# Moving one more head pair from the first attention phase to the second: new split constants, K/V slot map, streamed set, piece ring size, pair orders and the slot reused for up-projection weights

A Trainium2 kernel in raw Bass for eight cores, reviewed for correctness before it was run.

## The reference

~~~python
import numpy as np
import jax
import jax.numpy as jnp
def _softmax(x, axis=-1):
    return jax.nn.softmax(x, axis=axis)
def _gelu(x):
    return jax.nn.gelu(x, approximate=True)
def _silu(x):
    return jax.nn.silu(x)
def _sigmoid(x):
    return jax.nn.sigmoid(x)
def _layernorm(x, axis=-1, eps=1e-5):
    m = jnp.mean(x, axis=axis, keepdims=True)
    v = jnp.var(x, axis=axis, keepdims=True)
    return (x - m) / jnp.sqrt(v + eps)
def _scatter_add(tgt, idx, src, axis=0):
    return tgt.at[idx].add(src)
def _segment_sum(src, seg, n):
    return jax.ops.segment_sum(src, seg, n)
kernel_name = 'mk_seq_postln_d1_jaxref_1024_42c891'
def setup_inputs(seed: int = 0):
    np.random.seed(seed)
    _w = jnp.asarray
    def _L0_attn_setup():
        import jax, jax.numpy as jnp
        import numpy as np
        D_MODEL = 1024
        NUM_HEADS = 16
        HEAD_DIM = D_MODEL // NUM_HEADS
        B, L = (2, 2048)
        key = jax.random.key(seed)
        k1, k2, k3 = jax.random.split(key, 3)
        x = jax.random.normal(k1, (B, L, D_MODEL), dtype=jnp.float32)
        w_qkv = jax.random.normal(k2, (D_MODEL, 3 * D_MODEL), dtype=jnp.float32) / np.sqrt(D_MODEL)
        w_out = jax.random.normal(k3, (D_MODEL, D_MODEL), dtype=jnp.float32) / np.sqrt(D_MODEL)
        return {'x': x, 'w_qkv': w_qkv, 'w_out': w_out}
    _L0_attn_in = _L0_attn_setup()
    def _L0_ffn_setup():
        import jax, jax.numpy as jnp
        import numpy as np
        EPS = 1e-08
        def _ternary_linear(x, w):
            alpha = jnp.mean(jnp.abs(w))
            w_t = jnp.sign(w) * (jnp.abs(w) > 0.5 * alpha).astype(w.dtype)
            w_q = w + jax.lax.stop_gradient(w_t - w)
            d = x.shape[-1]
            rms = jnp.sqrt(jnp.sum(x * x, axis=-1, keepdims=True)) / jnp.sqrt(jnp.asarray(d, x.dtype))
            x_norm = x / (rms + EPS)
            return jnp.einsum('bsd,fd->bsf', x_norm, w_q)
        key = jax.random.key(seed)
        k1, k2, k3 = jax.random.split(key, 3)
        d_model, d_ff = (1024, 4096)
        B, S = (4, 4096)
        x = jax.random.normal(k1, (B, S, d_model), dtype=jnp.float32)
        w_up = jax.random.normal(k2, (d_ff, d_model), dtype=jnp.float32) * 0.02
        w_down = jax.random.normal(k3, (d_model, d_ff), dtype=jnp.float32) * 0.02
        return {'x': x, 'w_up': w_up, 'w_down': w_down}
    _L0_ffn_in = _L0_ffn_setup()
    _d = {
        "L0_attn_x": _L0_attn_in["x"],
        "L0_attn_w_qkv": _L0_attn_in["w_qkv"],
        "L0_attn_w_out": _L0_attn_in["w_out"],
        "L0_ffn_w_up": _L0_ffn_in["w_up"],
        "L0_ffn_w_down": _L0_ffn_in["w_down"],
    }
    _x0 = _d["L0_attn_x"]
    _d["L0_attn_x"] = jax.random.normal(jax.random.fold_in(jax.random.key(seed), 1), (8, 4096, 1024), dtype=_x0.dtype)
    del _x0
    return _d
def reference(L0_attn_x, L0_attn_w_qkv, L0_attn_w_out, L0_ffn_w_up, L0_ffn_w_down):
    def _L0_attn_ref(x, w_qkv, w_out):
        import jax, jax.numpy as jnp
        import numpy as np
        D_MODEL = 1024
        NUM_HEADS = 16
        HEAD_DIM = D_MODEL // NUM_HEADS
        B, L = (2, 2048)
        Bx, Lx, _ = x.shape
        qkv = (x @ w_qkv).reshape(Bx, Lx, 3, NUM_HEADS, HEAD_DIM)
        q = jnp.transpose(qkv[:, :, 0], (0, 2, 1, 3))
        k = jnp.transpose(qkv[:, :, 1], (0, 2, 1, 3))
        v = jnp.transpose(qkv[:, :, 2], (0, 2, 1, 3))
        scores = jnp.einsum('bhqd,bhkd->bhqk', q, k) / np.sqrt(HEAD_DIM).astype(np.float32)
        causal = jnp.triu(jnp.ones((Lx, Lx), dtype=bool), k=1)
        scores = jnp.where(causal, jnp.finfo(scores.dtype).min, scores)
        attn = jax.nn.softmax(scores, axis=-1)
        out = jnp.einsum('bhqk,bhkd->bhqd', attn, v)
        out = jnp.transpose(out, (0, 2, 1, 3)).reshape(Bx, Lx, D_MODEL)
        return out @ w_out
    def _L0_ffn_ref(x, w_up, w_down):
        import jax, jax.numpy as jnp
        import numpy as np
        EPS = 1e-08
        def _ternary_linear(x, w):
            alpha = jnp.mean(jnp.abs(w))
            w_t = jnp.sign(w) * (jnp.abs(w) > 0.5 * alpha).astype(w.dtype)
            w_q = w + jax.lax.stop_gradient(w_t - w)
            d = x.shape[-1]
            rms = jnp.sqrt(jnp.sum(x * x, axis=-1, keepdims=True)) / jnp.sqrt(jnp.asarray(d, x.dtype))
            x_norm = x / (rms + EPS)
            return jnp.einsum('bsd,fd->bsf', x_norm, w_q)
        h = jax.nn.gelu(_ternary_linear(x, w_up), approximate=False)
        return _ternary_linear(h, w_down)
    x = L0_attn_x
    x = _layernorm(x + _L0_attn_ref(x, L0_attn_w_qkv, L0_attn_w_out), axis=-1)
    x = _layernorm(x + _L0_ffn_ref(x, L0_ffn_w_up, L0_ffn_w_down), axis=-1)
    return x
~~~

## The kernel before

This version passed the check below.

~~~python
from collections import deque
from contextlib import ExitStack
import ml_dtypes
import numpy as np
import concourse.bass as bass
import concourse.mybir as mybir
from concourse.bass_utils import run_bass_kernel_spmd
F32 = mybir.dt.float32
BF16 = mybir.dt.bfloat16
FP8 = mybir.dt.float8e4
AF = mybir.ActivationFunctionType
ALU = mybir.AluOpType
AX = mybir.AxisListType
S = 4096
D = 1024
H = 16
FF = 4096
NP = 8
NCH = 8
NT = 32
NFB = 32
G1 = 4
G2 = NP - G1
EPS_LN = 1e-5
EPS_RMS = 1e-8
NSLOT = 3
KV_SLOT = {0: 0, 1: 1, 2: 2, 3: 0, 6: 1, 7: 2}
STREAM = (4, 5)
NKV = 7
W_ORDER = [0, 1, 2, 4, 3, 5, 6, 7]
ORDER2 = [4, 6, 5, 7]
UP_SLOT = 0
MM512, MM256, MM128 = 216.0, 112.0, 58.0
QKV_NS = 16 * MM512 + 32 * MM128
class Lane:
    def __init__(self, name):
        self.name = name
        self.items = []
        self.count = 0
        self.passed = {}
    def after(self, *tokens):
        for tok in tokens:
            if tok is not None and self.passed.get(tok[0], 0) < tok[1]:
                self.passed[tok[0]] = tok[1]
                self.items.append(["wait", tok, None, None])
    def put(self, op, *args, **kw):
        self.items.append([op, args, kw, None])
    def done(self):
        self.count += 1
        self.items[-1][3] = (self.name, 1)
        return (self.name, self.count)
    def dma(self, ring, out, in_):
        sem, val = ring.take()
        self.items.append(["dma_start", (out, in_), {}, (sem, 16)])
        return (sem, val)
    def play(self, ops, wait_ge, sems):
        for op, args, kw, inc in self.items:
            if op == "wait":
                wait_ge(sems[args[0]], args[1])
            else:
                ins = ops[op](*args, **kw)
                if inc is not None:
                    ins.then_inc(sems[inc[0]], inc[1])
class Ring:
    def __init__(self, name, size):
        self.names = [f"q_{name}{i}" for i in range(size)]
        self.n = 0
    def take(self):
        k, turn = self.n % len(self.names), self.n // len(self.names) + 1
        self.n += 1
        return (self.names[k], 16 * turn)
    def newest(self):
        size = len(self.names)
        return [(self.names[k], 16 * ((self.n - 1 - k) // size + 1))
                for k in range(min(size, self.n))]
class Banks:
    def __init__(self, tensors):
        self.tensors = tensors
        self.free = [None] * len(tensors)
        self.order = deque(range(len(tensors)))
    def take(self):
        k = self.order.popleft()
        return k, self.tensors[k]
    def give(self, k, token):
        self.free[k] = token
        self.order.append(k)
class Work:
    def __init__(self):
        self.gens = deque()
        self.credit = 0.0
        self.done = 0.0
        self.total = 0.0
        self.later = []
    def add(self, *gens):
        self.gens.extend(gens)
    def left(self):
        return max(self.total - self.done, 0.0)
    def defer(self, pieces, fn):
        self.later.append([pieces, fn])
    def tick(self, n=1):
        for item in self.later:
            item[0] -= n
        due = [fn for left, fn in self.later if left <= 0]
        self.later = [item for item in self.later if item[0] > 0]
        for fn in due:
            fn()
    def step(self):
        while self.gens:
            try:
                cost = next(self.gens[0])
                self.done += cost
                self.tick()
                return cost
            except StopIteration:
                self.gens.popleft()
        return None
    def pull(self, ns):
        self.credit += ns
        while self.credit > 0:
            cost = self.step()
            if cost is None:
                self.credit = 0.0
                return
            self.credit -= cost
    def finish(self):
        while self.step() is not None:
            pass
        while self.later:
            self.tick()
        self.credit = 0.0
def woven(main, every, *small):
    small = deque(small)
    for n, cost in enumerate(main):
        yield cost
        if n % every == every - 1 and small:
            yield from small.popleft()
    for gen in small:
        yield from gen
def build_program():
    nc = bass.Bass("TRN2", target_bir_lowering=False)
    x_h = nc.dram_tensor("x", [S, D], F32, kind="ExternalInput")
    xt_h = nc.dram_tensor("xt", [NCH, 128, 8 * 512], F32, kind="ExternalInput")
    wqkv_h = nc.dram_tensor("w_qkv", [NP, 3, 128, 1024], F32,
                            kind="ExternalInput")
    wout_h = nc.dram_tensor("w_out", [D, D], F32, kind="ExternalInput")
    wup_h = nc.dram_tensor("w_up", [NFB, 128, 1024], F32, kind="ExternalInput")
    wdn_h = nc.dram_tensor("w_down", [NFB, 128, 1024], F32,
                           kind="ExternalInput")
    out_h = nc.dram_tensor("out", [S, D], F32, kind="ExternalOutput")
    att_h = nc.dram_tensor("att_s", [S, 128 * G1], BF16)
    q_h = nc.dram_tensor("q_s", [G2, 128, S], BF16)
    kv_h = nc.dram_tensor("kv_s", [len(STREAM), NCH, 128, 1032], BF16)
    wup8_h = nc.dram_tensor("wup8_s", [128, NFB * 1024], FP8)
    wdn8_h = nc.dram_tensor("wdn8_s", [128, NFB * 1024], FP8)
    bf = ml_dtypes.bfloat16
    idn_h = nc.inline_tensor(np.eye(128, dtype=bf), "idn")
    tri_h = nc.inline_tensor(np.triu(np.ones((128, 128), np.float32)).astype(bf),
                             "tri")
    blk_np = np.zeros((128, 128), np.float32)
    blk_np[0:64, 0:64] = 1.0
    blk_np[64:128, 64:128] = 1.0
    blk_h = nc.inline_tensor(blk_np.astype(bf), "blk")
    o64_h = nc.inline_tensor(np.full((128, 128), 1.0 / 64.0, np.float32)
                             .astype(bf), "o64")
    onef_h = nc.inline_tensor(np.ones((128, 128), np.float32), "onef")
    pw_h = nc.inline_tensor(np.tile(np.array([[0.5, -0.5, -1.0]],
                                             np.float32), (128, 1)), "pw")
    ctx = ExitStack()
    def sb(stack, name, shape, dtype):
        return stack.enter_context(nc.sbuf_tensor(name, shape, dtype))
    idn = sb(ctx, "idn_s", [128, 128], BF16)
    tri = sb(ctx, "tri_s", [128, 128], BF16)
    blk = sb(ctx, "blk_s", [128, 128], BF16)
    o64 = sb(ctx, "o64_s", [128, 128], BF16)
    onef = sb(ctx, "onef_s", [128, 128], F32)
    pw = sb(ctx, "pw_s", [128, 3], F32)
    def power(k, n):
        return bass.AP(pw, k, [[3, 128], [0, n]])
    aas = sb(ctx, "aas", [128, 128], F32)
    thr = sb(ctx, "thr", [128, 8], F32)
    bias = sb(ctx, "bias", [128, 64], F32)
    nrm = sb(ctx, "nrm", [128, 4, 4], F32)
    nrb = sb(ctx, "nrb", [128, 4, 2], BF16)
    kmx = sb(ctx, "kmx", [128, 64], F32)
    rec = sb(ctx, "rec", [128, 2, 8], F32)
    st = sb(ctx, "st", [128, 4, 20], F32)
    st2 = sb(ctx, "st2", [128, 4, 16], F32)
    rr = sb(ctx, "rr", [128, 2, 8], F32)
    kt = sb(ctx, "kt", [128, NSLOT, S], BF16)
    vs = sb(ctx, "vs", [128, NSLOT, NT, 130], BF16)
    kv = sb(ctx, "kv", [128, NKV, 1032], BF16)
    NPB = 5
    pb = sb(ctx, "pb", [128, NPB, 2, 512], BF16)
    qs = sb(ctx, "qs", [128, 2, G2, 512], BF16)
    atto = sb(ctx, "atto", [128, 4, D], BF16)
    one = ExitStack()
    xT = sb(one, "xT", [128, NCH, 8, 512], BF16)
    qt = sb(one, "qt", [128, 2, S], BF16)
    wq = sb(one, "wq", [128, 2, 3, 8, 128], BF16)
    wr = sb(one, "wr", [128, 3, 1024], F32)
    wneg = sb(one, "wneg", [128, 1024], BF16)
    wter = sb(one, "wter", [128, 2, 1024], FP8)
    qst = sb(one, "qst", [128, 2, 512], BF16)
    sqb = sb(one, "sqb", [128, 2, 512], BF16)
    ast = sb(one, "ast", [128, 2, 4, 128], BF16)
    one.close()
    two = ExitStack()
    wo = sb(two, "wo", [128, 8, D], BF16)
    wupa = sb(two, "wupa", [128, 16, 8, 128], FP8)
    wdn8 = sb(two, "wdn8", [128, NFB, 1024], FP8)
    hT = sb(two, "hT", [128, NFB, 256], BF16)
    aT = sb(two, "aT", [128, 8, 512], BF16)
    xnT = sb(two, "xnT", [128, 8, 256], BF16)
    yb = sb(two, "yb", [128, 4, D], F32)
    xn = sb(two, "xn", [128, 2, D], BF16)
    acc = sb(two, "acc", [128, 512], F32)
    hsq = sb(two, "hsq", [128, 512], F32)
    kt8 = kt.bitcast(FP8)
    vs8 = vs.bitcast(FP8)
    def wup_block(fb, ch):
        if fb < 16:
            return wupa[:, fb, ch, :]
        if fb < 24:
            return bass.AP(kt8, 2 * UP_SLOT * S + 1024 * (fb - 16) + 128 * ch,
                           [[2 * NSLOT * S, 128], [1, 128]])
        return bass.AP(vs8, 2 * UP_SLOT * NT * 130 + 1024 * (fb - 24)
                       + 128 * ch, [[2 * NSLOT * NT * 130, 128], [1, 128]])
    sc = [ctx.enter_context(nc.psum_tensor(f"sc{i}", [128, 2, 512], F32))
          for i in range(2)]
    pv = ctx.enter_context(nc.psum_tensor("pv", [128, 2, 512], F32))
    mm = [ctx.enter_context(nc.psum_tensor(f"mm{i}", [128, 512], F32))
          for i in range(2)]
    mmb = [m.bitcast(BF16) for m in mm]
    banks = Banks(mm)
    T, V, A, G, Y = (Lane(n) for n in ("t", "v", "a", "g", "y"))
    rings = {n: Ring(n, k) for n, k in dict(
        c=1, x=16, wq=6, qst=2, ast=2, wr=3, wter=2, qs=2, att=1, wo=2,
        w8=8, xr=4, out=4, kvs=2, kv=NKV).items()}
    for dst, src in ((idn, idn_h), (tri, tri_h), (blk, blk_h), (o64, o64_h),
                     (onef, onef_h), (pw, pw_h)):
        ctok = Y.dma(rings["c"], dst[:], src[:])
    w_tok, x_tok, w_last = {}, {}, {}
    def load_w(n, *parts):
        p = W_ORDER[n]
        if n >= 2:
            G.after(w_last[W_ORDER[n - 2]])
        for part in parts:
            w_tok[p, part] = G.dma(
                rings["wq"], wq[:, n % 2, part],
                wqkv_h[p, part].rearrange("p (c n) -> p c n", n=128))
    def load_x(c, half):
        x_tok[c, half] = G.dma(
            rings["x"], xT[:, c, 4 * half:4 * half + 4],
            xt_h[c, :, 2048 * half:2048 * half + 2048]
            .rearrange("p (c n) -> p c n", n=512))
    load_w(0, 1)
    load_x(0, 0)
    load_x(0, 1)
    load_w(0, 0, 2)
    load_w(1, 1, 0, 2)
    for c in range(1, NCH):
        for half in range(2):
            load_x(c, half)
    V.put("memset", bass.AP(kv, 576, [[NKV * 1032, 128], [1032, NKV],
                                      [65, 8]]), 1.0)
    V.put("memset", bass.AP(vs, 64, [[NSLOT * NT * 130, 128],
                                     [65, NSLOT * NT * 2]]), 1.0)
    ones_tok = V.done()
    q_tok, k_tok, v_tok, b_tok, qs_tok = {}, {}, {}, {}, {}
    att_end = {}
    kv_free = {}
    def evict(k, tq, out, in_, *more):
        V.after(tq, *more)
        V.put("tensor_copy", out, in_)
        tok = V.done()
        banks.give(k, tok)
        return tok
    def qkv(p, c):
        n = W_ORDER.index(p)
        w = wq[:, n % 2]
        if p in STREAM:
            ki = rings["kvs"].n % 2
            kdst = kv[:, ki, 0:512]
            vdst = bass.AP(kv, 1032 * ki + 512,
                           [[NKV * 1032, 128], [130, 4], [65, 2], [1, 64]])
            k_busy, v_busy = [kvs_free[ki], ksq_done[ki]], [kvs_free[ki]]
        else:
            slot = KV_SLOT[p]
            kdst = kt[:, slot, 512 * c:512 * c + 512]
            vdst = bass.AP(vs, (slot * NT + 4 * c) * 130,
                           [[NSLOT * NT * 130, 128], [130, 4], [65, 2],
                            [1, 64]])
            k_busy = v_busy = [kv_free.get(slot)]
        def gemm(part):
            k, bank = banks.take()
            T.after(w_tok[p, part], banks.free[k])
            for ch in range(8):
                T.after(x_tok[c, ch // 4])
                T.put("matmul", bank[:], w[:, part, ch, :], xT[:, c, ch, :],
                      start=(ch == 0), stop=(ch == 7))
                if ch % 2 and ch < 7:
                    yield 2 * MM512
            gemm_out.append((k, bank, T.done()))
        gemm_out = []
        yield from gemm(1)
        k, bank, tq = gemm_out.pop()
        k_tok[p, c] = evict(k, tq, kdst, bank[:], *k_busy)
        G.after(k_tok[p, c], nrm_free[0])
        G.put("tensor_tensor", sqb[:, 0], kdst, kdst, ALU.mult)
        sk = G.done()
        if p in STREAM:
            ksq_done[ki] = sk
        work.defer(6, lambda: norm(p, c, 0, sk))
        yield 2 * MM512
        yield from gemm(0)
        k, bank, tq = gemm_out.pop()
        if p < G1:
            qdst = qt[:, p % 2, 512 * c:512 * c + 512]
            q_tok[p, c] = evict(k, tq, qdst, bank[:], att_end.get(p - 2))
        else:
            i = rings["qst"].n % 2
            qdst = qst[:, i]
            q_tok[p, c] = evict(k, tq, qdst, bank[:], qst_free[i],
                                qsq_done[i])
            Y.after(q_tok[p, c])
            qs_tok[p, c] = Y.dma(rings["qst"],
                                 q_h[p - G1, :, 512 * c:512 * c + 512], qdst)
        G.after(q_tok[p, c], nrm_free[1])
        G.put("tensor_tensor", sqb[:, 1], qdst, qdst, ALU.mult)
        sq = G.done()
        if p >= G1:
            qst_free[i] = qs_tok[p, c]
            qsq_done[i] = sq
        work.defer(6, lambda: norm(p, c, 1, sq))
        yield 2 * MM512
        k, bank = banks.take()
        T.after(w_tok[p, 2], banks.free[k])
        for t4 in range(4):
            for ch in range(8):
                T.put("matmul", bank[:, 128 * t4:128 * t4 + 128],
                      xT[:, c, ch, 128 * t4:128 * t4 + 128],
                      w[:, 2, ch, :], start=(ch == 0), stop=(ch == 7))
            if t4 < 3:
                yield 8 * MM128
        tq = T.done()
        if c == NCH - 1:
            w_last[p] = tq
            if n + 2 < NP:
                load_w(n + 2, 1, 0, 2)
        v_tok[p, c] = evict(
            k, tq, vdst, bank[:].rearrange("p (t h e) -> p t h e", t=4, e=64),
            ones_tok, *v_busy)
        if p in STREAM:
            Y.after(k_tok[p, c], v_tok[p, c])
            kvs_tok[p, c] = kvs_free[ki] = Y.dma(
                rings["kvs"], kv_h[STREAM.index(p), c], kv[:, ki])
        yield 8 * MM128
        if p == W_ORDER[-1]:
            free_xT(c, tq)
    def norm(p, c, which, sq):
        i = (W_ORDER.index(p) * NCH + c) % 4
        if W_ORDER.index(p) < 2:
            i = 2 * (c % 2) + W_ORDER.index(p)
        col = p * NCH + c
        k, bank = banks.take()
        T.after(sq, banks.free[k], ctok)
        T.put("matmul", bank[:], blk[:], sqb[:, which], start=True, stop=True)
        tq = nrm_free[which] = T.done()
        V.after(tq, nrm_read.get(i))
        V.put("reduce_max", nrm[:, i, which:which + 1], bank[:], axis=AX.X)
        tok = V.done()
        banks.give(k, tok)
        V.after(tok)
        if which == 0:
            if c == 0:
                V.put("tensor_copy", kmx[:, col:col + 1], nrm[:, i, 0:1])
            else:
                V.put("tensor_max", kmx[:, col:col + 1],
                      kmx[:, col - 1:col], nrm[:, i, 0:1])
            V.after(V.done())
            return
        V.put("tensor_mul", nrb[:, i, 0:1], nrm[:, i, 1:2],
              kmx[:, col:col + 1])
        both = V.done()
        work.defer(4, lambda: bound(p, c, i, both))
    def bound(p, c, i, both):
        col = p * NCH + c
        k, bank = banks.take()
        T.after(both, banks.free[k])
        T.put("matmul", bank[:, 0:1], o64[:], nrb[:, i, 0:1], start=True,
              stop=True)
        V.after(T.done())
        V.put("tensor_copy", nrm[:, i, 2:3], bank[:, 0:1])
        tok = V.done()
        banks.give(k, tok)
        G.after(tok, ctok)
        G.put("tensor_tensor", nrm[:, i, 3:4], nrm[:, i, 2:3], pw[:, 0:1],
              ALU.pow)
        G.after(G.done())
        G.put("tensor_scalar", bias[:, col:col + 1], nrm[:, i, 3:4],
              -0.125 * 1.01, 30.0, ALU.mult, ALU.add)
        b_tok[p, c] = nrm_read[i] = G.done()
    kvs_tok, kvs_free, ksq_done = {}, [None, None], [None, None]
    nrm_read = {}
    nrm_free = [None, None]
    qst_free = [None, None]
    qsq_done = [None, None]
    state = {"u": 0, "pv_free": None}
    exp_tok, pv_tok = {}, {}
    pend = deque()
    o_tok, ast_tok = {}, {}
    aT_read = {}
    def parts(c, js):
        rows = [(j, max(0, j - 4 * c), 0) for j in js]
        if len(js) == 2:
            rows[1] = (js[1], 3, -384)
        return rows
    pieces = [(p, c, k) for c in range(NCH) for p in ORDER2 if p in STREAM
              for k in range(c + 1)]
    kv_tok = {}
    def load_piece(n, *free):
        if n < len(pieces):
            p, c, k = pieces[n]
            Y.after(kvs_tok[p, k], *free)
            kv_tok[p, c, k] = Y.dma(rings["kv"], kv[:, n % NKV],
                                    kv_h[STREAM.index(p), k])
    def keys(p, c, j, h):
        if p in STREAM:
            n = pieces.index((p, c, j // 4)) % NKV
            return kv[64 * h:64 * h + 64, n,
                      128 * (j % 4):128 * (j % 4) + 128]
        return kt[64 * h:64 * h + 64, KV_SLOT[p], 128 * j:128 * j + 128]
    def values(p, c, j, h):
        if p in STREAM:
            n = pieces.index((p, c, j // 4)) % NKV
            at = 512 + 130 * (j % 4) + 65 * h
            return kv[:, n, at:at + 65]
        return vs[:, KV_SLOT[p], j, 65 * h:65 * h + 65]
    def emit_qk(p, c, js):
        u = state["u"]
        state["u"] += 1
        sct = sc[u % 2]
        pbt = u % NPB
        if p < G1:
            q = qt[:, p % 2, 512 * c:512 * c + 512]
            T.after(q_tok[p, c])
        else:
            q = qs[:, c % 2, p - G1]
            T.after(qload_tok[c])
        rows = parts(c, js)
        T.after(kv_tok[p, c, js[-1] // 4] if p in STREAM
                else k_tok[p, js[-1] // 4], exp_tok.get(u - 2))
        for j, r, shift in rows:
            for h in range(2):
                T.put("matmul", sct[:, h, 128 * r + shift:512 + shift],
                      keys(p, c, j, h), q[64 * h:64 * h + 64, 128 * r:512],
                      start=True, stop=True, tile_position=(64 * h, 0))
        tq = T.done()
        off = 0 if len(js) == 2 else 128 * rows[0][1]
        A.after(tq, pv_tok.get(u - NPB), b_tok[p, c])
        col = p * NCH + c
        A.put("activation", pb[:, pbt, :, off:512], sct[:, :, off:512],
              AF.Exp, bias=bias[:, col:col + 1], scale=0.125)
        tok = exp_tok[u] = A.done()
        if js[0] >= 4 * c:
            V.after(tok, ctok)
            n = len(js)
            m = pb[:, pbt, :, off:off + 128 * n].rearrange(
                "p h (n q) -> p h n q", q=128)
            V.put("tensor_tensor", m, m,
                  bass.AP(tri, 0, [[128, 128], [0, 2], [0, n], [1, 128]]),
                  ALU.mult)
            tok = V.done()
        pend.append((u, p, c, js, tok))
    def emit_pv():
        u, p, c, js, tok = pend.popleft()
        T.after(tok)
        if p not in STREAM:
            T.after(v_tok[p, js[-1] // 4])
        if js[0] == 0:
            T.after(state["pv_free"])
        last = {0: 4 * c, 1: 4 * c + 1, 2: 4 * c + 2, 3: 4 * c + 2}
        for j, r, shift in parts(c, js):
            for h in range(2):
                for s in range(r, 4):
                    T.put("matmul", pv[:, h, 66 * s:66 * s + 65],
                          pb[:, u % NPB, h,
                             128 * s + shift:128 * s + shift + 128],
                          values(p, c, j, h),
                          start=(j == 0 and s == 0), stop=(j == last[s]),
                          skip_group_check=True)
        pv_tok[u] = T.done()
        k = js[-1] // 4
        if p in STREAM and js[-1] == (4 * c + 2 if k == c else 4 * k + 3):
            load_piece(pieces.index((p, c, k)) + NKV, pv_tok[u])
        if js[-1] == 4 * c + 2:
            if c == NCH - 1:
                att_end[p] = pv_tok[u]
                kv_free[KV_SLOT.get(p)] = pv_tok[u]
            epilogue(p, c, pv_tok[u])
    def epilogue(p, c, tq):
        i = (p * NCH + c) % 2
        V.after(tq)
        V.put("reciprocal", rec[:, i].rearrange("p (h s) -> p h s", h=2),
              bass.AP(pv, 64, [[1024, 128], [512, 2], [66, 4]]))
        V.after(V.done())
        if p < G1:
            k = rings["ast"].n % 2
            V.after(ast_free[k])
            dst = bass.AP(ast, 512 * k, [[1024, 128], [64, 2], [128, 4],
                                         [1, 64]])
        else:
            V.after(aT_read.get(c - 1))
            dst = bass.AP(atto, 128 * p, [[4 * D, 128], [64, 2], [D, 4],
                                          [1, 64]])
        V.put("tensor_tensor", dst,
              bass.AP(pv, 0, [[1024, 128], [512, 2], [66, 4], [1, 64]]),
              bass.AP(rec, 8 * i, [[16, 128], [4, 2], [1, 4], [0, 64]]),
              ALU.mult)
        o_tok[p, c] = state["pv_free"] = V.done()
        if p < G1:
            Y.after(o_tok[p, c])
            ast_tok[p, c] = ast_free[k] = Y.dma(
                rings["ast"],
                att_h[512 * c:512 * c + 512, 128 * p:128 * p + 128]
                .rearrange("(s q) d -> q s d", q=128),
                ast[:, k])
    ast_free = [None, None]
    side_end = None
    neg_read = {}
    wr_tok = {}
    wr_read = {}
    w8_tok = {}
    def weight_tile(n):
        return wup_h[n] if n < 32 else wdn_h[n - 32]
    def fetch(n):
        if n < 128:
            Y.after(wr_read.get(n - 3))
            wr_tok[n] = Y.dma(rings["wr"], wr[:, n % 3], weight_tile(n % 64))
    def weights():
        for n in range(3):
            fetch(n)
        yield 0.0
        for n in range(64):
            V.after(wr_tok[n])
            for h in range(2):
                V.put("tensor_reduce", aas[:, 2 * n + h:2 * n + h + 1],
                      wr[:, n % 3, 512 * h:512 * h + 512], AX.X,
                      ALU.add, apply_absolute_value=True)
                wr_read[n] = V.done()
                if h == 1:
                    fetch(n + 3)
                yield 680.0
        V.after(wr_read[63])
        V.put("reduce_sum", thr[:, 0:2],
              aas[:].rearrange("p (w n) -> p w n", w=2), axis=AX.X)
        tok = V.done()
        k, bank = banks.take()
        T.after(tok, ctok, banks.free[k])
        T.put("matmul", bank[:, 0:2], onef[:], thr[:, 0:2], start=True,
              stop=True)
        tq = T.done()
        V.after(tq)
        V.put("tensor_scalar", thr[:, 2:4], bank[:, 0:2],
              0.5 / float(FF * D), None, ALU.mult)
        tok = V.done()
        banks.give(k, tok)
        V.after(tok)
        V.put("tensor_scalar", thr[:, 4:6], thr[:, 2:4], -1.0, None, ALU.mult)
        tok = V.done()
        yield 800.0
        wt_free = [None, None]
        nonlocal side_end
        for n in range(64, 128):
            t = n - 64
            up = 0 if t < 32 else 1
            V.after(wr_tok[n], tok)
            for h in range(2):
                part = wr[:, n % 3, 512 * h:512 * h + 512]
                V.after(neg_read.get(h))
                V.put("tensor_scalar", wneg[:, 512 * h:512 * h + 512], part,
                      thr[:, 4 + up:5 + up], None, ALU.is_lt)
                neg = V.done()
                yield 400.0
                V.after(neg, wt_free[t % 2])
                V.put("scalar_tensor_tensor",
                      wter[:, t % 2, 512 * h:512 * h + 512], part,
                      thr[:, 2 + up:3 + up], wneg[:, 512 * h:512 * h + 512],
                      ALU.is_gt, ALU.subtract, saturate=False)
                wr_read[n] = side_end = neg_read[h] = V.done()
                if h == 0:
                    yield 720.0
            dst = (wup8_h if t < 32 else wdn8_h)[:, 1024 * (t % 32):
                                                 1024 * (t % 32) + 1024]
            Y.after(wr_read[n])
            w8_tok[t] = wt_free[t % 2] = Y.dma(rings["wter"], dst,
                                               wter[:, t % 2])
            fetch(n + 3)
            yield 720.0
    work = Work()
    side = weights()
    side_credit = [0.0]
    def side_pull(ns):
        side_credit[0] += ns
        while side_credit[0] > 0.0:
            cost = next(side, None)
            if cost is None:
                return
            side_credit[0] -= cost
    LAG = 2
    full = sum(4 * c + 2.5 for c in range(NCH))
    fill = [(p, c) for c in range(NCH) for p in W_ORDER[:2]]
    fill += [(p, c) for p in W_ORDER[2:] for c in range(NCH)]
    qload_tok = {}
    def load_q(c):
        Y.after(*[qs_tok[p, c] for p in range(G1, NP)])
        qload_tok[c] = Y.dma(
            rings["qs"], qs[:, c % 2],
            q_h[:, :, 512 * c:512 * c + 512].rearrange("g p n -> p g n"))
    def att_units(pairs, c):
        units = [(j,) for j in range(4 * c + 1)]
        units += [(4 * c + 1, 4 * c + 3), (4 * c + 2,)]
        return [(p, c, js) for p in pairs for js in units]
    att_tok, wo_tok, w8l_tok = {}, {}, {}
    def load_att(c):
        Y.after(*[ast_tok[p, c] for p in range(G1)])
        Y.after(aT_read.get(c - 1))
        att_tok[c] = Y.dma(
            rings["att"], atto[:, :, 0:128 * G1],
            att_h[512 * c:512 * c + 512].rearrange("(s q) d -> q s d", q=128))
    xr_tok, out_tok = {}, {}
    def load_x_rows(i):
        if i < NT:
            Y.after(side_end, *rings["wter"].newest(), out_tok.get(i - 4))
            xr_tok[i] = Y.dma(rings["xr"], yb[:, i % 4],
                              x_h[128 * i:128 * i + 128, :])
    def free_xT(c, tq):
        if c < 2:
            G.after(tq)
            wo_tok[c] = G.dma(
                rings["wo"], wo[:, 4 * c:4 * c + 4, :],
                wout_h[512 * c:512 * c + 512, :]
                .rearrange("(c p) n -> p c n", p=128))
            return
        for _ in side:
            pass
        if c == 2:
            for i in range(4):
                load_x_rows(i)
        t, q = (0, c - 2) if c < 4 else (1, c - 4)
        Y.after(tq, *[w8_tok[32 * t + 8 * q + i] for i in range(8)])
        w8l_tok[t, q] = Y.dma(
            rings["w8"], bass.AP((wupa, wdn8)[t], 8192 * q,
                                 [[(16 + 16 * t) * 1024, 128], [1, 8192]]),
            (wup8_h, wdn8_h)[t][:, 8192 * q:8192 * q + 8192])
    def drain(lag, more):
        while pend and len(pend) > lag + more * (pend[0][3][0] == 0):
            emit_pv()
    side_pace = 64 * 3600.0 / (G1 * full * 0.92 - 45.0)
    work.add(*[qkv(*x) for x in fill])
    work.total = len(fill) * QKV_NS
    to_do = G1 * full + 2.5 * G2 - 1.0
    for p in range(G1):
        for c in range(NCH):
            while (p, c) not in b_tok:
                work.step()
            units = att_units([p], c)
            if p == G1 - 1 and c == NCH - 1:
                while (7, 1) not in qs_tok:
                    work.step()
                load_q(1)
                load_att(0)
                units = att_units(ORDER2, 0) + units
            elif p == G1 - 1 and c == NCH - 2:
                while (7, 0) not in b_tok:
                    work.step()
                load_q(0)
                for n in range(NKV):
                    load_piece(n, *rings["kvs"].newest())
            for unit in units:
                wide = 0.5 if unit[2] == (4 * unit[1] + 2,) else 1.0
                emit_qk(*unit)
                left = work.left()
                rate = left / max(to_do, 1.0)
                if p == 0 and c < 5:
                    rate = max(rate, 2 * QKV_NS / (4 * c + 2.5))
                to_do -= wide
                work.pull(rate * wide)
                if p > 0 or c >= 4:
                    side_pull(side_pace * wide)
                drain(LAG, 2)
    work.finish()
    Y.after(("t", T.count))
    load_q(2)
    while pend:
        emit_pv()
    for q in range(2):
        Y.after(att_end[G1 - 1], *[w8_tok[16 + 8 * q + i] for i in range(8)])
        dst = (bass.AP(kt8, 2 * UP_SLOT * S, [[2 * NSLOT * S, 128], [1, 8192]])
               if q == 0 else
               bass.AP(vs8, 2 * UP_SLOT * NT * 130,
                       [[2 * NSLOT * NT * 130, 128], [1, 8192]]))
        w8l_tok[0, 2 + q] = Y.dma(
            rings["w8"], dst,
            wup8_h[:, 8192 * (2 + q):8192 * (3 + q)])
    edge = [(ln.name, ln.count) for ln in (T, V, A, G)]
    for name in ("qst", "ast"):
        edge += rings[name].newest()
    aT_tok, proj_end, xn_tok, xn_read, xnT_tok, x1_tok = {}, {}, {}, {}, {}, {}
    up_end, gelu_tok, down_end, acc_tok, acc_read, r2_tok = ({}, {}, {}, {},
                                                             {}, {})
    def att_trans(c):
        def tile(tt):
            k, _ = banks.take()
            T.after(banks.free[k], att_tok[c], ctok,
                    *[o_tok[p, c] for p in range(G1, NP)])
            for ch in range(8):
                T.put("transpose", mmb[k][:, 128 * ch:128 * ch + 128],
                      atto[:, tt, 128 * ch:128 * ch + 128], idn[:])
            tq = T.done()
            if tt == 3:
                aT_read[c] = tq
                if c + 1 < NCH:
                    load_att(c + 1)
            aT_tok[4 * c + tt] = evict(
                k, tq, aT[:, :, 128 * tt:128 * tt + 128],
                mmb[k][:, 0:1024].rearrange("p (c n) -> p c n", n=128),
                proj_end.get(4 * c + tt - 4), w_last[7])
            yield 8 * MM128
        return [tile(tt) for tt in range(4)]
    def proj(i):
        y = yb[:, i % 4]
        s = st[:, i % 4]
        stats = []
        for h in range(2):
            k, bank = banks.take()
            T.after(banks.free[k], aT_tok[i], wo_tok[0], wo_tok[1])
            for ch in range(8):
                T.put("matmul", bank[:],
                      aT[:, ch, 128 * (i % 4):128 * (i % 4) + 128],
                      wo[:, ch, 512 * h:512 * h + 512], start=(ch == 0),
                      stop=(ch == 7))
                if ch == 3:
                    yield 4 * MM512
            tq = T.done()
            yh = y[:, 512 * h:512 * h + 512]
            V.after(tq, xr_tok[i])
            V.put("tensor_tensor", yh, bank[:], yh, ALU.add)
            tok = V.done()
            banks.give(k, tok)
            V.after(tok)
            V.put("bn_stats", s[:, 6 * h:6 * h + 6], yh)
            stats.append(V.done())
            yield 4 * MM512
        proj_end[i] = tq
        V.after(*stats)
        V.put("bn_aggr", s[:, 12:14], s[:, 0:12])
        G.after(V.done())
        G.put("tensor_scalar", s[:, 14:15], s[:, 13:14], EPS_LN, None, ALU.add)
        G.after(G.done())
        G.put("tensor_tensor", s[:, 15:17], s[:, 13:15], power(0, 2), ALU.pow)
        G.after(G.done())
        G.put("tensor_scalar", s[:, 17:18], s[:, 16:17], EPS_RMS, None,
              ALU.mult)
        G.after(G.done())
        G.put("tensor_tensor", s[:, 17:18], s[:, 17:18], s[:, 15:16], ALU.add)
        G.after(G.done())
        G.put("tensor_tensor", s[:, 18:20], s[:, 16:18], power(2, 2), ALU.pow)
        tok = G.done()
        def normed():
            V.after(tok, xn_read.get(i - 2), *edge)
            V.put("tensor_scalar", xn[:, i % 2], y, s[:, 12:13], s[:, 19:20],
                  ALU.subtract, ALU.mult)
            xn_tok[i] = V.done()
            V.after(xn_tok[i])
            V.put("tensor_scalar", y, y, s[:, 12:13], s[:, 18:19],
                  ALU.subtract, ALU.mult)
            x1_tok[i] = V.done()
        work.defer(6, normed)
    def xn_trans(i):
        while i not in xn_tok:
            work.tick()
        k, _ = banks.take()
        T.after(banks.free[k], xn_tok[i])
        for ch in range(8):
            T.put("transpose", mmb[k][:, 128 * ch:128 * ch + 128],
                  xn[:, i % 2, 128 * ch:128 * ch + 128], idn[:])
        tq = xn_read[i] = T.done()
        xnT_tok[i] = evict(
            k, tq, xnT[:, :, 128 * (i % 2):128 * (i % 2) + 128],
            mmb[k][:, 0:1024].rearrange("p (c n) -> p c n", n=128),
            up_end.get(i // 2 - 1))
        yield 8 * MM128
    def up(s):
        for g in range(16):
            k, bank = banks.take()
            T.after(banks.free[k], xnT_tok[2 * s], xnT_tok[2 * s + 1],
                    w8l_tok[0, g // 4])
            for b in range(2):
                for ch in range(8):
                    T.put("matmul", bank[:, 256 * b:256 * b + 256],
                          wup_block(2 * g + b, ch), xnT[:, ch, :],
                          start=(ch == 0), stop=(ch == 7))
            tq = T.done()
            h = hT[:, 2 * g:2 * g + 2, :].rearrange("p a n -> p (a n)")
            A.after(tq, down_end.get(2 * s - 1))
            A.put("activation", h, bank[:], AF.Gelu)
            tok = gelu_tok[s, g] = A.done()
            banks.give(k, tok)
            V.after(tok, acc_read.get(s - 1), acc_tok.get(s))
            if g == 0:
                V.put("tensor_tensor", acc[:], h, h, ALU.mult)
            else:
                V.put("tensor_tensor", hsq[:], h, h, ALU.mult)
                V.after(V.done())
                V.put("tensor_tensor", acc[:], acc[:], hsq[:], ALU.add)
            acc_tok[s] = V.done()
            if g == 15:
                V.after(acc_tok[s])
                V.put("tensor_tensor", acc[:, 0:256], acc[:, 0:256],
                      acc[:, 256:512], ALU.add)
                acc_tok[s] = V.done()
            up_end[s] = tq
            yield UP_COST
    def sums(s):
        k, bank = banks.take()
        T.after(banks.free[k], acc_tok[s])
        for t in range(2):
            T.put("matmul", bank[:, t:t + 1], acc[:, 128 * t:128 * t + 128],
                  onef[:, 0:1], start=True, stop=True)
        tq = acc_read[s] = T.done()
        r = rr[:, s % 2]
        V.after(tq)
        V.put("tensor_scalar", r[:, 0:2], bank[:, 0:2], 1.0 / FF, None,
              ALU.mult)
        tok = V.done()
        banks.give(k, tok)
        G.after(tok)
        G.put("tensor_tensor", r[:, 2:4], r[:, 0:2], power(0, 2), ALU.pow)
        G.after(G.done())
        G.put("tensor_scalar", r[:, 4:6], r[:, 2:4], EPS_RMS, None, ALU.add)
        G.after(G.done())
        G.put("tensor_tensor", r[:, 6:8], r[:, 4:6], power(2, 2), ALU.pow)
        r2_tok[s] = G.done()
        yield 60.0
    def down(i):
        s = i // 2
        y = yb[:, i % 4]
        z = st2[:, i % 4]
        stats = []
        for h in range(2):
            k, bank = banks.take()
            T.after(banks.free[k])
            for fb in range(NFB):
                T.after(gelu_tok[s, fb // 2])
                if h == 0 or fb == 0:
                    T.after(w8l_tok[1, fb // 8])
                T.put("matmul", bank[:],
                      hT[:, fb, 128 * (i % 2):128 * (i % 2) + 128],
                      wdn8[:, fb, 512 * h:512 * h + 512], start=(fb == 0),
                      stop=(fb == NFB - 1))
                if fb % 4 == 3 and fb < NFB - 1:
                    yield 4 * MM512
            tq = T.done()
            yh = y[:, 512 * h:512 * h + 512]
            V.after(tq, x1_tok[i], r2_tok[s])
            V.put("scalar_tensor_tensor", yh, bank[:],
                  rr[:, s % 2, 6 + i % 2:7 + i % 2], yh, ALU.mult, ALU.add)
            tok = V.done()
            banks.give(k, tok)
            V.after(tok)
            V.put("bn_stats", z[:, 6 * h:6 * h + 6], yh)
            stats.append(V.done())
            yield 4 * MM512
        down_end[i] = tq
        V.after(*stats)
        V.put("bn_aggr", z[:, 12:14], z[:, 0:12])
        G.after(V.done())
        G.put("tensor_scalar", z[:, 14:15], z[:, 13:14], EPS_LN, None, ALU.add)
        G.after(G.done())
        G.put("tensor_tensor", z[:, 15:16], z[:, 14:15], power(1, 1), ALU.pow)
        tok = G.done()
        def normed():
            V.after(tok)
            V.put("tensor_scalar", y, y, z[:, 12:13], z[:, 15:16],
                  ALU.subtract, ALU.mult)
            Y.after(V.done())
            out_tok[i] = Y.dma(rings["out"], out_h[128 * i:128 * i + 128, :],
                               y)
            load_x_rows(i + 4)
        work.defer(4, normed)
    UP_COST = 8 * MM256
    for s in range(2, 19):
        gens, last, total = [], [], 0.0
        half = s - 2
        prev = s - 3
        trans = []
        if s % 2 == 0 and 0 <= half < 16:
            trans = att_trans(half // 2)
            total += 32 * MM128
        if 0 <= prev < 16:
            gens.append(woven(down(2 * prev), 3, sums(prev), *trans))
            total += 60 + 64 * MM512
        else:
            gens += trans
        if 0 <= half < 16:
            gens += [proj(2 * half), proj(2 * half + 1)]
            total += 32 * MM512
            trans = [xn_trans(2 * half), xn_trans(2 * half + 1)]
            total += 16 * MM128
        else:
            trans = []
        if 0 <= prev < 16:
            gens.append(woven(down(2 * prev + 1), 5, *trans))
            total += 64 * MM512
        else:
            last = trans
        work.add(*gens)
        if 0 <= prev and half < 16:
            work.add(up(half))
            total += 10 * UP_COST
        if s < 16:
            c = s // 2
            units = att_units(ORDER2, c)
            m = len(units) // 2
            units = units[:m] if s % 2 == 0 else units[m:]
            pace = total / len(units)
            if s == 2:
                pace *= 2.0
            for n in range(0, len(units), 2):
                for unit in units[n:n + 2]:
                    emit_qk(*unit)
                work.pull(pace * len(units[n:n + 2]))
                drain(LAG, 1)
            work.pull(UP_COST)
            while pend:
                emit_pv()
            work.add(*last)
            if s % 2 == 1 and c + 2 < NCH:
                Y.after(("t", T.count))
                load_q(c + 2)
        if 0 <= half < 16 and prev < 0:
            work.add(up(half))
        work.finish()
    Y.after(*rings["out"].newest())
    sems = {ln.name: ctx.enter_context(nc.semaphore("sem_" + ln.name))
            for ln in (T, V, A, G)}
    for ring in rings.values():
        for name in ring.names:
            sems[name] = ctx.enter_context(nc.semaphore(name))
    with ctx, two, nc.Block("main") as block:
        @block.tensor
        def _(e):
            T.play({"matmul": e.matmul, "transpose": e.transpose}, e.wait_ge,
                   sems)
        @block.vector
        def _(e):
            V.play({"memset": e.memset, "tensor_copy": e.tensor_copy,
                    "tensor_tensor": e.tensor_tensor,
                    "tensor_scalar": e.tensor_scalar,
                    "scalar_tensor_tensor": e.scalar_tensor_tensor,
                    "tensor_reduce": e.tensor_reduce,
                    "reduce_max": e.reduce_max, "reduce_sum": e.reduce_sum,
                    "tensor_max": e.tensor_max, "tensor_mul": e.tensor_mul,
                    "reciprocal": e.reciprocal, "bn_stats": e.bn_stats,
                    "bn_aggr": e.bn_aggr}, e.wait_ge, sems)
        @block.scalar
        def _(e):
            A.play({"activation": e.activation}, e.wait_ge, sems)
        @block.gpsimd
        def _(e):
            G.play({"dma_start": e.dma_start,
                    "tensor_tensor": e.tensor_tensor,
                    "tensor_scalar": e.tensor_scalar}, e.wait_ge, sems)
        @block.sync
        def _(e):
            Y.play({"dma_start": e.dma_start}, e.wait_ge, sems)
    return nc
_NC_CACHE = {}
def kernel(L0_attn_x, L0_attn_w_qkv, L0_attn_w_out, L0_ffn_w_up,
           L0_ffn_w_down):
    x = np.ascontiguousarray(np.asarray(L0_attn_x, dtype=np.float32))
    wqkv = np.asarray(L0_attn_w_qkv, dtype=np.float32)
    wout = np.ascontiguousarray(np.asarray(L0_attn_w_out, dtype=np.float32))
    wup = np.asarray(L0_ffn_w_up, dtype=np.float32)
    wdn = np.asarray(L0_ffn_w_down, dtype=np.float32)
    B = x.shape[0]
    xt = np.ascontiguousarray(
        x.reshape(B, NCH, 512, 8, 128).transpose(0, 1, 4, 3, 2)
    ).reshape(B, NCH, 128, 8 * 512)
    wqkv = np.ascontiguousarray(
        wqkv.reshape(8, 128, 3, NP, 128).transpose(3, 2, 1, 0, 4)
    ).reshape(NP, 3, 128, 1024)
    wup = np.ascontiguousarray(
        wup.reshape(NFB, 128, 8, 128).transpose(0, 3, 2, 1)
    ).reshape(NFB, 128, 1024)
    wdn = np.ascontiguousarray(wdn.T).reshape(NFB, 128, 1024)
    if "nc" not in _NC_CACHE:
        _NC_CACHE["nc"] = build_program()
    nc = _NC_CACHE["nc"]
    in_maps = [{"x": x[b], "xt": xt[b], "w_qkv": wqkv, "w_out": wout,
                "w_up": wup, "w_down": wdn} for b in range(B)]
    res = run_bass_kernel_spmd(nc, in_maps, core_ids=list(range(B)))
    out = np.stack([np.asarray(res.results[b]["out"]) for b in range(B)],
                   axis=0)
    return out.astype(np.float32)
~~~

## The change

The kernel runs eight head pairs in two phases. In the first, attention overlaps QKV projection and weight ternarisation; in the second, it overlaps the output projection and the FFN. The change moves one pair to the second phase (`G1 = 3`), so pairs 3, 4 and 5 stream K/V through DRAM, while pairs 6 and 7 take the resident slots left by pairs 0 and 1. The piece ring shrinks to six to pay for the wider `qs`, and the slot of pair 2, the last first-phase pair, receives the remaining ternary up-projection weights.

~~~diff
--- before.py
+++ after.py
@@ -18,19 +18,19 @@
 NP = 8
 NCH = 8
 NT = 32
 NFB = 32
-G1 = 4
+G1 = 3
 G2 = NP - G1
 EPS_LN = 1e-5
 EPS_RMS = 1e-8
 NSLOT = 3
-KV_SLOT = {0: 0, 1: 1, 2: 2, 3: 0, 6: 1, 7: 2}
-STREAM = (4, 5)
-NKV = 7
-W_ORDER = [0, 1, 2, 4, 3, 5, 6, 7]
-ORDER2 = [4, 6, 5, 7]
-UP_SLOT = 0
+KV_SLOT = {0: 0, 1: 1, 2: 2, 6: 0, 7: 1}
+STREAM = (3, 4, 5)
+NKV = 6
+W_ORDER = [0, 1, 2, 3, 4, 5, 6, 7]
+ORDER2 = [3, 6, 4, 7, 5]
+UP_SLOT = 2
 MM512, MM256, MM128 = 216.0, 112.0, 58.0
 QKV_NS = 16 * MM512 + 32 * MM128
 class Lane:
     def __init__(self, name):
~~~

## The check

The check is the build for the chip, then a run in the instruction-level simulator with its race detector on. The run must end, and the outputs must be finite and agree with the reference within bounds. The ways it can end:

A. it passes
B. a data race: two accesses to the same memory (SBUF, PSUM or DRAM) that nothing orders, a PSUM bank conflict among them
C. a semaphore race: a wait that different increments can meet, or an increment or clear that is not ordered with a wait and can change what the wait sees
D. deadlock or hang: instructions wait on each other for ever, whether the build finds the cycle, the simulator stops, or the run times out
E. NaN or inf turns up in an output or on the way
F. wrong values: finite, but they differ from the reference by more than the check allows
G. a read of memory that was never written or still holds another tile's data, or an access out of bounds
H. the build refuses the kernel: no space, an operand or instruction that the hardware rules do not allow, or a check of the builder such as low-precision accumulation
I. the chip stops the program with an error

## The review, before the run

**Space and shapes.** `qs` grows from 8192 to 10240 bytes per partition and `kv` falls from 14448 to 12384, a net of minus 16 bytes. `att_s`, `q_s`, `load_att` and the epilogue's branch all follow `G1`/`G2`, and `kv_s` follows `STREAM`. Safe.

**K/V slots.** Pair 6 reuses slot 0 and pair 7 slot 1. Their projections are fill entries 48 and 56. Pair 0 ends near entry 23.8 and pair 1 near 43, so `kv_free` is already set for both. `UP_SLOT = 2` belongs to pair 2, and its loads wait on `att_end[G1 - 1]`. Safe.

**Streamed pieces.** All 24 `kvs` stores are emitted before `(7, 0)` enters `b_tok`, and the first `load_piece` calls wait on `rings["kvs"].newest()`. Pool's squares of `kv[:, ki]` are covered through `qsq_done`, `q_tok` and `qs_tok` in `load_q(0)`. Six pieces exceed what the lag of two units keeps open. Safe.

**Phase-two overlays.** `xT` release, `side_end` and `edge` keep their structure. `load_att(0)` needs only pairs 0 to 2, which exist by then. Safe.

**`qt` reuse: least trust.** Pair 2 writes `qt[:, 0]`, which holds pair 0's queries. The guard is `q_tok[p, c] = evict(k, tq, qdst, bank[:], att_end.get(p - 2))`. `att_end[0]` is set only when the last PV unit of (0, 7) is emitted. Before that, `.get` returns None and `after` skips it. Safety then depends on pacing: projection (2, c) must be emitted after every QK of (0, c). Earlier reads are covered by `tq`, since the Trainium skill's TensorE page says matmuls complete in program order. Later reads are not.

Pacing with the new constants:
- `full` = 132, so `to_do` = 3·132 + 12.5 − 1 = 407.5. One projection costs 5312, in eight steps of 432 and four of 464; the total is 339968.
- The first `b_tok` forces 17 steps, or 7472. Chunks 0 to 2 then pull 10624 each, so chunk 3 starts at 39344 with `to_do` = 388.
- From there the rate is `left / to_do`, about 774.8 per unit. After unit (28,) of (0, 7), `to_do` is 277 and the pulled work is 339968 − 277·774.8, about 125347. Overshoot is below 464 and lowers this to no less than 125214.
- Projection (2, 7) is fill entry 23 and starts at 122176. Its Q evict is emitted in step 8, which runs once the pulled work exceeds 122176 + 7·432 = 125200.

So step 8 runs in the pull after unit (28,), before QK units (29, 31) and (30,) of pair 0 chunk 7 are emitted. `att_end.get(0)` is None. Vector's copy into `qt[:, 0, 3584:4096]` waits only for its own GEMM.

Step 9 needs 125632 and does not run in that pull. Next on TensorE come PV of unit 26 and QK (29, 31), which reads `qt[:, 0]` columns 3712 to 4095. Its waits are `q_tok[0, 7]`, `k_tok[0, 7]` and `exp_tok[u - 2]`, all tokens that predate the copy. Nothing orders the Vector write and these TensorE reads.

The next pull runs step 9. The K norm then takes the Q evict's bank and waits for that copy, so QK (30,) certainly reads pair 2's queries. Without a detector, the result would be wrong values.

**Why it held before.** With `to_do` = 537 the rate was about 0.109 projections per unit, so pair 0 ended near entry 20. Only about four chunks of pair 2 had been written, all to query chunks already consumed. Pair 3's reuse of `qt[:, 1]` had similar slack. The faster pace removes that margin.

**Semaphores, NaN, deadlock.** Tokens are counted per lane and per ring name, and no missing dictionary entry or wait cycle appears. The exponent bound logic is unchanged.

A 2%, B 86%, C 1%, D 2%, E 1%, F 6%, G 1%, H 1%, I 0%

Forecast: B.

## The result

The version failed with a data race.

~~~text
RaceCondition: Single-core race (core 0)
WRITE(qt) without proper synchronization with prior op READ(qt) which is PE instruction #2500, but this WRITE is only synchronized with PE instructions through #2491.
Prior Instruction I-2912 :  PE Matmult out=[dt.float32@sc0_set+128:[[1024, 128], [1, 384]]] in=[dt.bfloat16@qt_set+3712:[[8192, 64], [1, 384]], dt.bfloat16@kt_set+3712:[[12288, 64], [1, 128]]] start_tensor_calc=True stop_tensor_calc=True tile_size=(64, 128) tile_position=(0, 0) 
Current Instruction I-24270 : DVE TensorCopy out=[dt.bfloat16@qt_set+3584:[[8192, 128], [1, 512]]] in=[dt.float32@mm0_set:[[512, 128], [1, 512]]]  update:S[sem_v]++1
~~~

## The repair

A later version passed the same check. Against the failing version:

~~~diff
--- before.py
+++ after.py
@@ -27,7 +27,7 @@
 KV_SLOT = {0: 0, 1: 1, 2: 2, 6: 0, 7: 1}
 STREAM = (3, 4, 5)
 NKV = 6
-W_ORDER = [0, 1, 2, 3, 4, 5, 6, 7]
+W_ORDER = [0, 1, 3, 2, 4, 5, 6, 7]
 ORDER2 = [3, 6, 4, 7, 5]
 UP_SLOT = 2
 MM512, MM256, MM128 = 216.0, 112.0, 58.0
~~~

## Why

The fault is a guard that turns into nothing when its token does not exist yet. Pair 2's queries go to `qt[:, 0]`, the half that holds pair 0's queries. The wait meant to protect all of pair 0's readers is `att_end.get(p - 2)` in `q_tok[p, c] = evict(k, tq, qdst, bank[:], att_end.get(p - 2))`.

`att_end[0]` is set in `emit_pv` when the last PV unit of (0, 7) is emitted. Before that `.get` yields None, and `after` drops it through `if tok is not None`. Vector then waits only for its own GEMM.

**Why the new constants reach that case.** `G1 = 3` lowers `to_do` from 537 to 407.5 while the projection total stays 339968, so each attention unit pulls more projection work.
- From chunk 3 of pair 0 the rate is about 774.8 per unit.
- After unit (28,) of (0, 7), `to_do` is 277 and about 125347 has been pulled.
- With `W_ORDER = [0, 1, 2, 3, ...]`, projection (2, 7) is fill entry 23 and starts at 122176. Its Q copy belongs to step 8, which runs once the pulled work exceeds 125200.
- So the copy is emitted after QK (28,), but before QK (29, 31) and (30,) of the same chunk.

**The message agrees.** The write at `qt_set+3584`, 512 columns, is half 0, chunk 7. The read at `qt_set+3712`, 384 columns, with keys at `kt_set+3712`, is j = 29 with r = 1, the first matmul of unit (29, 31).

The instruction numbers also fit. After the GEMM's last matmul comes PV of unit 26, with two heads and four query blocks: eight matmuls. If the GEMM ends at #2491, PV takes #2492 to #2499 and the first QK matmul is #2500, as reported. In the simulated order that read came first, and the checker objected because nothing makes the later write wait for it.

**In the passing version** the rate was about 576, so pair 0 ended near fill entry 20. Only about four chunks of pair 2 had been written. Those overwrote query chunks whose reads preceded the GEMM on TensorE, so `tq` covered them.

**The repair** is one line, `W_ORDER = [0, 1, 3, 2, 4, 5, 6, 7]`. The pace does not change. Pair 3 now takes entries 16 to 23 and, since 3 is not below `G1`, writes its queries to `qst` and DRAM. Pair 2 moves to entries 24 to 31.

The last PV of pair 0 is emitted after two more units of pair 1, at about 128059 pulled. The Q copy of (2, 0) is in the step that begins at 127488 + 3024 = 130512. `att_end[0]` therefore exists by then, and Vector's wait on `tq`, a later TensorE token, covers it for (2, 0) and every later chunk. That is a cure for this schedule, not a silenced check.

The guard is still conditional, so another change of pace can empty it again. A build-time assertion that `p - 2` is in `att_end` for `p >= 2` (stricter than needed: it would also refuse the earlier version), or that the same chunk's attention was already emitted, would expose this (not run).

`KV_SLOT`, `STREAM`, `NKV`, `ORDER2` and `UP_SLOT` enter neither `to_do`, the order of `fill` nor the `qt` guard, so they are not the cause; they are unchanged by the repair, and the repaired version passed.

## On a chip

It would do harm: the Trainium skill's overview says engines run in parallel and that unsynchronised access to the same memory is a real hazard. By the code, the K norm matmul emitted in the next pull waits for pair 2's copy before QK (30,) of pair 0, so that unit would compute scores from the wrong pair's queries, while unit (29, 31) depends on timing. This rests on the code and that page; no chip run is shown.

## The review in hindsight

The forecast was right, and so was the place: the review named `qt` reuse as the part deserving least trust, and the tool reported exactly that buffer.

The deciding step was reading `att_end.get(p - 2)` as possibly None and then asking when the token is set relative to the copy at build time. The review did not settle for "the guard is there". It counted the forced 17 steps, the rate of 774.8 and the threshold of 125200, and placed the Q copy between unit (28,) and unit (29, 31).

The tool's offsets confirm that pair of accesses. The review's order of "PV of unit 26 and QK (29, 31)" also explains the gap between #2491 and #2500: eight PV matmuls, then the read.

The step was close: the review's own lower bound of 125214 clears 125200 by only 14. Keeping that bound, instead of rounding to fill entries, is what made the claim firm. Its remark on why the earlier version held, at a slower pace, also stands up to recounting.

## What to carry to other kernels

When a builder looks a dependency token up with `.get` and skips None, the wait exists only if the producer was emitted earlier, so count emission order for every trip, above all where a buffer half is reused. A change to constants that set the pace of interleaved work can empty such a guard without touching its line. In-order completion on TensorE covers reads emitted before the GEMM whose token is waited on, and none emitted after it.
